# A change to a kernel

A Trainium2 kernel in raw Bass. Each change is traced through the code before it is run; then its result is given, and at the end why.

## The inputs

From the reference program:

~~~python
kernel_name = 'mk_gnn_preln_d4_gnn_r32_ba7d56'
~~~

The reference program's inputs, by name, type and shape:

~~~text
x: float32 [3125, 64]
src: int32 [53125]
dst: int32 [53125]
edge_attr_3: float32 [53125, 3]
edge_attr_64: float32 [53125, 64]
edge_weight: float32 [53125]
L0_gnn_W_self: float32 [64, 64]
L0_gnn_b_self: float32 [64]
L0_gnn_W_neigh: float32 [64, 64]
L0_gnn_b_neigh: float32 [64]
L1_gnn_Wd1: float32 [3, 64]
L1_gnn_bd1: float32 [64]
L1_gnn_g1: float32 [64]
L1_gnn_b1: float32 [64]
L1_gnn_Wd2: float32 [64, 64]
L1_gnn_bd2: float32 [64]
L1_gnn_g2: float32 [64]
L1_gnn_b2: float32 [64]
L1_gnn_W1: float32 [64, 64]
L1_gnn_W2: float32 [64, 64]
L1_gnn_W3: float32 [64, 64]
L2_gnn_u: float32 [16, 64]
L2_gnn_W1: float32 [128, 64]
L2_gnn_b1: float32 [64]
L2_gnn_g1: float32 [64]
L2_gnn_be1: float32 [64]
L2_gnn_W2: float32 [128, 64]
L2_gnn_b2: float32 [64]
L2_gnn_g2: float32 [64]
L2_gnn_be2: float32 [64]
~~~

## The kernel

This version passes the check below. Parts that the changes do not touch are left out, as marked.

~~~python
import numpy as np
import concourse.bass as bass
from concourse import mybir
from contextlib import ExitStack
F32 = mybir.dt.float32
BF16 = mybir.dt.bfloat16
F32R = mybir.dt.float32r
I32 = mybir.dt.int32
U8 = mybir.dt.uint8
U16 = mybir.dt.uint16
U32 = mybir.dt.uint32
ALU = mybir.AluOpType
# ... lines 13 to 49 left out
def build(nc, T, out):
    ctx = ExitStack()
    with ctx:
# ... lines 53 to 55 left out
        def S(name, slot=None):
            key = name if slot is None else f"{name} [{slot}]"
            if key not in sems:
                sems[key] = ctx.enter_context(nc.semaphore(key.replace(" ", "_").strip("]").replace("[", "")))
            return sems[key]
        ring_unit = {
            "L0 msg made": 1, "L1 w2 transposed": 1, "L1 split": 1,
            "L2 pair scanned": 1, "L2 pair transposed": 1, "L2 pair evacuated": 1, "L2 pair stored": 32,
            "damp made": 1, "diff made": 1, "logits made": 1,
            "ea product made": 1, "ea transposed": 1, "eaT copied": 1, "eu made": 1,
            "evacuated": 1, "expd made": 1, "hidden made": 1, "hidden summed": 1,
            "d stored": 16, "in transposed": 1,
            "m evacuated": 1, "m scanned": 1, "m transposed": 1, "neg made": 1,
            "out transposed": 1,
            "s scanned": 1, "scan stored": 16, "scanned": 1,
# ... lines 71 to 73 left out
        def n_chunks(before, n, each=1):
# ... lines 75 to 91 left out
        def n_scanned(layer, n):
            return n_chunks((0, 1, None, 2)[layer], n)
        def n_out_transposed(layer, n):
            return n_chunks((0, 1, None, 2)[layer], n)
        def n_evacuated(layer, n):
            return n_chunks((0, 1, None, 2)[layer], n)
# ... lines 98 to 149 left out
        W = sb("W", [128, 12, 128])
# ... lines 151 to 157 left out
        ident = sb("ident", [128, 128])
        ones = sb("ones", [128, 128])
        upper = sb("upper", [128, 128])
        both = sb("both", [128, 128])
# ... lines 162 to 193 left out
        P = ctx.enter_context(nc.psum_tensor("psum", [128, 8, 512], F32))
# ... lines 195 to 203 left out
        msg = [a(CH) for _ in range(2)]
        x3t = a(2 * 128)
        mlp = [a(2 * CH) for _ in range(2)]
        square = [a(2 * CH), mlp[1]]
        y1 = [a(CH) for _ in range(2)]
        dout = [a(2 * CH) for _ in range(2)]
# ... lines 210 to 217 left out
        dch = [a(CH) for _ in range(3)]
        neg = [a(CH) for _ in range(2)]
        soft = [a(2 * CH) for _ in range(2)]
        val = a(CH)
        wsplit = [a(2 * CH) for _ in range(2)]
        mrun = [a(CH) for _ in range(2)]
        srun = [a(CH) for _ in range(2)]
        orun = [a(CH) for _ in range(2)]
        ostage1 = [a(2 * J * 3 * D).rearrange("p (h j d) -> p h j d", h=2, j=J) for _ in range(2)]
# ... lines 227 to 230 left out
        parts = {2: [kept(NW).rearrange("p (b d) -> p b d", d=D) for _ in range(2)],
                 3: [exact(NW).rearrange("p (b d) -> p b d", d=D) for _ in range(2)]}
        onehot = {2: [*[kept(2 * CH) for _ in range(3)], *[spare_r[:, n * 2 * CH:(n + 1) * 2 * CH] for n in range(2)],
                      ea3_r[:, :], ostage_r[:, :]], 3: [exact(2 * CH) for _ in range(2 * NU)]}
        over_agg, over_h, over_tabs, over_w1n = (take(NSCRATCH + n, rounded) for n in
                                                 (0, NV * 3, NV * 3 + 2 * NW, NV * 3 + 2 * NW + NBP * 2 * D))
        parts[1] = [over_agg(NW).rearrange("p (b d) -> p b d", d=D) for _ in range(2)]
        onehot[1] = [*onehot[2][3:5], over_agg(2 * CH), *[over_h(2 * CH) for _ in range(3)],
                     *[over_tabs(2 * CH) for _ in range(3)], over_w1n(2 * CH)]
        rowb = [spared(CH).bitcast(U16) for _ in range(2)]
        quarter = [spared(3 * CH // 4).bitcast(U8).rearrange("p (q e) -> p q e", q=3) for _ in range(2)]
# ... lines 242 to 279 left out
        def events(i, first=False):
# ... lines 281 to 290 left out
        def _(sp):
# ... lines 292 to 311 left out
            for hf in range(2):
                sp.dma_start(dst_rows[hf * NCH:hf * NCH + 1, 1:CH + 1], T["dst"][hf * B0:hf * B0 + CH].unsqueeze(0)) \
# ... lines 314 to 319 left out
            def load_blocks(done, matrices):
                for sl in halves:
                    for slot, m in matrices:
                        sp.dma_start(W[sl, slot, sl], m).then_inc(S(done), 16)
# ... lines 324 to 329 left out
            sp.dma_start(Wd1[X3:X3 + 1, :, :], T["L1_gnn_bd1"].partition_broadcast(J * 2).unsqueeze(0)) \
                .then_inc(S("weights loaded"), 16)
            for n in range(0, BROWS, 32):
                sp.dma_start(brow[n:n + 1, :, :], T["L1_gnn_bd2"].partition_broadcast(J * 2).unsqueeze(0)) \
# ... lines 334 to 352 left out
            def store_scan(layer, i, k):
                sp.wait_ge(S("evacuated", k), n_evacuated(layer, i + 1))
# ... lines 355 to 404 left out
            def l1_store(i, k):
                sp.wait_ge(S("evacuated", k), n_evacuated(1, i + 1))
# ... lines 407 to 451 left out
            with sp.Fori(0, NIT // 2) as n:
                for slot in range(2):
                    sp.wait_ge(S("L2 pair evacuated", slot), past(n + 1))
# ... lines 455 to 479 left out
        def _(pool):
            pool.memset(ident[:, :], 0.0).then_inc(S("consts begun"), 1)
            pool.memset(upper[:, :], 1.0).then_inc(S("consts begun"), 1)
            pool.iota(iota_i, [[1, 128]], base=0, channel_multiplier=0).then_inc(S("iota made"), 1)
            pool.iota(node_i[:, :], [[128, NB]], base=0, channel_multiplier=1).then_inc(S("iota made"), 1)
            pool.wait_ge(S("consts begun"), 2)
            pool.affine_select(out=ident[:, :], in_=ident[:, :], compare_op=ALU.not_equal, fill=1.0, base=0,
                               pattern=[[-1, 128]], channel_multiplier=1).then_inc(S("ident made"), 1)
            pool.affine_select(out=upper[:, :], in_=upper[:, :], compare_op=ALU.is_ge, fill=0.0, base=0,
                               pattern=[[1, 128]], channel_multiplier=-1).then_inc(S("ident made"), 1)
            for n, name in enumerate(("L1_gnn_bd1", "L1_gnn_g1", "L1_gnn_b1", "L1_gnn_bd2", "L1_gnn_g2", "L1_gnn_b2",
                                      "L2_gnn_b1", "L2_gnn_g1", "L2_gnn_be1", "L2_gnn_b2", "L2_gnn_g2", "L2_gnn_be2")):
                if n in (BD1, BD2):
                    continue
                for hf in range(2):
                    pool.dma_start(cols[halves[hf], n:n + 1], T[name].rearrange("(p a) -> p a", a=1)) \
                        .then_inc(S("columns loaded"), 16)
            def gather_chunk(layer, k, i, out, done):
                for j in range(J):
                    for hf in range(2):
                        pool.indirect_dma_start(
                            out=out[:, j, hf, :], out_offset=None, in_=tab[layer],
                            in_offset=bass.IndirectOffsetOnAxis(
                                ap=idx[:, j, hf * NCH + 2 * i + k:hf * NCH + 2 * i + k + 1].bitcast(U32), axis=0)) \
                            .then_inc(done, 16)
            def first_gathers():
                for n in range(NQ):
                    for m in range(2):
                        for k in range(2):
                            i = n * 2 + m
                            if n:
                                pool.wait_ge(S("L0 msg made", k), past(i - 1))
                            gather_chunk(0, k, i, Gw(k, D, m), S("gathered", 2 * m + k))
            def wide_gathers():
                for g, c in enumerate(FETCHED[1]):
                    pool.wait_ge(S("L1 split", g % 2), past(g // 2))
                    gather_chunk(1, c % 2, c // 2, Gw(g % 2, 2 * D), S("wide gathered", g % 2))
            def last_rows(layer, width):
                scans_stored(pool, layer)
                if layer == 1:
                    pool.wait_ge(S("index parts and w1 stored"), 48)
                    for row, table, n in ((span_row, segs[1], 0), (span_w1, w1tab, 1)):
                        pool.indirect_dma_start(
                            out=row, out_offset=None, in_=table,
                            in_offset=bass.IndirectOffsetOnAxis(ap=spanidx[:, n:n + 1], axis=0)) \
                            .then_inc(S("span rows"), 16)
                for part, r in PARTS.items():
                    for b in range(r.start, r.stop):
                        pool.indirect_dma_start(
                            out=agg[:, b * width:(b + 1) * width], out_offset=None, in_=segs[layer],
                            in_offset=bass.IndirectOffsetOnAxis(ap=rowidx[:, b:b + 1], axis=0)) \
                            .then_inc(S(f"last rows {part}"), 16)
            pool.wait_ge(S("table stored", 0), 32)
            pool.wait_ge(*stage("indices made"))
            first_gathers()
            pool.wait_ge(*stage("rowidx made"))
            pool.wait_ge(S("index parts and w1 stored"), 32)
            last_rows(0, D)
            pool.wait_ge(S("table stored", 1), 48)
            wide_gathers()
            last_rows(1, 3 * D)
            pool.wait_ge(S("table stored", 2), 48)
            for g, c in enumerate(FETCHED[2]):
                if g >= 4:
                    read = FETCHED[2][g - 4]
                    pool.wait_ge(S("hidden summed", read % 2), past(n_same(FETCHED[2], read)))
                gather_chunk(2, c % 2, c // 2, Gw(g % 2, D, g // 2 % 2), S("gathered", g % 4))
            last_rows(2, D)
            pool.wait_ge(S("table stored", 3), 32)
            for g, c in enumerate(FETCHED[3]):
                if g >= 4:
                    pool.wait_ge(S("in transposed", g % 2), n_in_transposed(3, (g - 4) // 2 + 1))
                gather_chunk(3, c % 2, c // 2, Gw(g % 2, D, g // 2 % 2), S("gathered", g % 4))
            last_rows(3, D)
        @block.tensor
        def _(pe):
            def to_channels(src, made, done, part=None, b=0):
                pe.wait_ge(*stage(made))
                for q in PAIRS[part] if part else range(NPAIR):
                    last = nc.tensor.transpose(PF[:, b * 512 + q * 128:b * 512 + (q + 1) * 128],
                                               src[:, 2 * q:2 * q + 2, :].rearrange("p b d -> p (b d)"), ident[:, :])
                last.then_inc(stage_of(done), 1)
            def linear(rhs, b, done, part=None):
                for q in PAIRS[part] if part else range(NPAIR):
# ... lines 564 to 569 stand in the diff
                                               ident[0:NROW, 0:NROW])
                last.then_inc(stage_of(done), 1)
            pe.wait_ge(S("ident made"), 2)
            pe.wait_ge(*stage("src converted"))
            rows_transposed(src_f, J, 7, "indices transposed")
            pe.wait_ge(S("weight rows loaded"), 32)
            rows_transposed(wgt_rows, J, 1, "edge weights transposed")
            pe.wait_ge(S("attr rows loaded"), 32)
            rows_transposed(ea3_rows, NX, 4, "edge attrs transposed")
            pe.wait_ge(*stage("weights ready"))
            for n in range(2):
                last = nc.tensor.transpose(P[:, 0, n * 128:(n + 1) * 128], W[:, WSELF + n, :], ident[:, :])
            last.then_inc(stage_of("L0 weights transposed"), 1)
            pe.wait_ge(*stage("L0 weights copied"))
            to_channels(h, "h0 made b", "h0 transposed")
            pe.wait_ge(*stage("first onehots made"))
            for t in range(HPRE):
                last = nc.tensor.matmul(P[:, 7, 0:NB], one_p[0:HR, t * 128:(t + 1) * 128],
                                        one_b[0:HR, t * NB:(t + 1) * NB], start=(t == 0), stop=True,
                                        skip_group_check=True)
            last.then_inc(stage_of("first hist added"), 1)
            def x3_transposes(m, event=None):
                if event is not None:
                    pe.wait_ge(S("gelu made"), past(event))
                for k in range(2):
                    last = nc.tensor.transpose(P[0:X3, 4, k * 128:(k + 1) * 128],
                                               ea3[:, 2 * m + k, :], ident[:, :])
                last.then_inc(S("x3 transposed"), 1)
            def mlp1_products(m, first=False):
                pe.wait_ge(S("x3 copied"), m + 1)
                if not first:
                    pe.wait_ge(S("norms1 made"), m)
                for k in range(2):
                    last = nc.tensor.matmul(P[:, k, :], x3t[0:X3 + 1, k * 128:(k + 1) * 128],
                                            Wd1[:, :, :].rearrange("p r d -> p (r d)"), start=True, stop=True)
                last.then_inc(S("mlp1 made"), 1)
            def mlp2_products():
                for k in range(2):
                    nc.tensor.matmul(P[:, 2 + k, :], bones[0:BROWS, :], brow3[0:BROWS, :], start=True, stop=True)
                    for j in range(J):
                        last = nc.tensor.matmul(P[:, 2 + k, j * 128:(j + 1) * 128], y1[k][:, j::J], W[:, WD2, :],
                                                start=False, stop=True, skip_group_check=True)
                last.then_inc(S("mlp2 made"), 1)
            def norm_transpose(layer, k):
                for j in range(J):
                    last = nc.tensor.transpose(P[:, 4, j::J],
# ... lines 616 to 623 stand in the diff
            def l0_out(i, k):
                pe.wait_ge(S("scanned", k), n_scanned(0, i + 1))
                pe.wait_ge(S("evacuated", 1 - k), n_evacuated(0, i + k))
                for j in range(J):
                    last = nc.tensor.transpose(P[:, 6, j * 128:(j + 1) * 128], scanb[k][:, j::J], ident[:, :])
                last.then_inc(S("out transposed", k), 1)
            def l0_hist(i):
                pe.wait_ge(S("onehots made"), i + 1)
                for t in range(HSTEP):
                    last = nc.tensor.matmul(P[:, 7, 0:NB], one_p[0:HR, t * 128:(t + 1) * 128],
                                            one_b[0:HR, t * NB:(t + 1) * NB], start=False, stop=True,
                                            skip_group_check=True)
                last.then_inc(S("hist added"), 1)
            def l0_body(i, first=False, more=True):
                g = events(i, first)
                if more:
                    x3_transposes(i + 1, g)
# ... lines 641 to 646 stand in the diff
                if more:
                    mlp1_products(i + 1)
                pe.wait_ge(S("gelu made"), past(g + 1))
                norm_transpose(0, 1)
                if not first:
                    l0_out(i - 1, 1)
                pe.wait_ge(S("gelu made"), past(g + 2))
# ... lines 654 to 659 stand in the diff
                    norm_transpose(1, 1)
# ... lines 661 to 666 stand in the diff
            mlp1_products(0, first=True)
            l0_body(0, first=True)
            for i in range(1, NIT - 1):
                l0_body(i)
            l0_body(NIT - 1, more=False)
            l0_out(NIT - 1, 1)
            pe.wait_ge(*stage("counts copied"))
            nc.tensor.matmul(P[:, 7, 64:64 + NB], upper[:, :], small[:, 0, 0:NB], start=True, stop=True)
            nc.tensor.matmul(P[:, 7, 96:96 + NB], ones[:, :], small[:, 0, 0:NB], start=True, stop=True) \
                .then_inc(stage_of("prefix made"), 1)
            mlp2_products()
            pe.wait_ge(S("norms2 made"), past(NIT))
            for k in range(2):
                pe.wait_ge(S("gelu made"), past(events(NIT) + k))
                norm_transpose(1, k)
            pe.wait_ge(*stage("span parts made"))
            nc.tensor.matmul(P[:, 7, 128:130], ones[:, :], small[:, 7, 0:2], start=True, stop=True) \
                .then_inc(stage_of("span parts summed"), 1)
            pe.wait_ge(*stage("rows indexed"))
            pe.wait_ge(S("gelu made"), past(events(NIT) + 2))
            pe.wait_ge(S("later weights loaded"), 16 * 16)
            linear(W[:, WSELF_T, :], 4, "self made")
            def l0_neighbours(part):
                to_channels(tmp, f"L0 merged {part}", f"agg0 transposed {part}", part)
                pe.wait_ge(*stage(f"agg0T copied {part}"))
                pe.wait_ge(*stage("x self added"))
                linear(W[:, WNEIGH_T, :], 4, f"neigh made {part}", part)
            def l1_tables(part):
                to_channels(h, f"h1 made {part}", f"h1 transposed {part}", part)
                pe.wait_ge(*stage(f"h1T copied {part}"))
                linear(W[:, W2, :], 4, f"w2 made {part}", part)
                linear(W[:, W3, :], 0, f"w3 made {part}", part)
            l0_neighbours("a")
            l0_neighbours("b")
            l1_tables("a")
            l0_neighbours("c")
            l1_tables("b")
            l1_tables("c")
            for part in PARTS:
                pe.wait_ge(*stage(f"w2 copied {part}"))
                linear(W[:, W1, :], 4, f"w1 made {part}", part)
            pe.wait_ge(*stage("w3 copied c"))
            pe.wait_ge(*stage("w1 copied c"))
            def l1_out_m(i, k):
                pe.wait_ge(S("m scanned", k), past(i + 1))
                pe.wait_ge(S("m evacuated", 1 - k), past(i + k))
                for j in range(J):
                    last = nc.tensor.transpose(P[:, 2, j * 128:(j + 1) * 128], mrun[k][:, j::J], ident[:, :])
                last.then_inc(S("m transposed", k), 1)
            def l1_out(i, k):
                pe.wait_ge(S("scanned", k), n_scanned(1, i + 1))
                pe.wait_ge(S("evacuated", 1 - k), n_evacuated(1, i + k))
                for n, run in enumerate((srun[k], orun[k])):
                    for j in range(J):
                        last = nc.tensor.transpose(P[:, 3 + n, j * 128:(j + 1) * 128], run[:, j::J], ident[:, :])
                last.then_inc(S("out transposed", k), 1)
            def l1_logits(c):
                k = c % 2
                pe.wait_ge(S("diff made", 1 - k), past(c // 2 + k))
                if c in FETCHED[1]:
                    g = FETCHED[1].index(c)
                    pe.wait_ge(S("L1 split", g % 2), past(g // 2 + 1))
                    for j in range(J):
                        last = nc.tensor.transpose(P[:, 0, j::J], wsplit[g % 2][:, j * 128:(j + 1) * 128], ident[:, :])
                else:
                    m = MULTIPLIED[1].index(c)
                    pe.wait_ge(S("L1 quarters picked", 1), m + 1)
                    last = nc.tensor.matmul(P[:, 0, :], W[:, W2NEG, :], rows[m % 2], start=True, stop=True)
                last.then_inc(S("L1 w2 transposed", k), 1)
            def l1_values(c):
                k = c % 2
                pe.wait_ge(S("d loaded", c % 3), 16 * (c // 3 + 1))
                pe.wait_ge(S("eu made", 1 - k), past(c // 2 + k))
                nc.tensor.matmul(P[:, 1, :], ident[:, :], dch[c % 3], start=True, stop=True)
                if c in FETCHED[1]:
                    g = FETCHED[1].index(c)
                    for j in range(J):
                        last = nc.tensor.matmul(P[:, 1, j::J], wsplit[g % 2][:, CH + j * 128:CH + (j + 1) * 128],
                                                ident[:, :], start=False, stop=True, skip_group_check=True)
                else:
                    last = nc.tensor.matmul(P[:, 1, :], W[:, W3, :], rows[MULTIPLIED[1].index(c) % 2], start=False,
                                            stop=True, skip_group_check=True)
# ... lines 749 to 783 left out
            pe.wait_ge(S("evacuated", 1), n_evacuated(1, NIT))
            for part in PARTS:
                to_channels(h, f"h2 made {part}", f"h2 transposed {part}", part)
                pe.wait_ge(*stage(f"h2T copied {part}"))
                linear(W[:, W1A, :], 4, f"w1a made {part}", part)
            pe.wait_ge(*stage("w1a copied c"))
            def multiply(layer, m, hf, bank):
# ... lines 791 to 793 left out
                for u in range(NU):
# ... lines 795 to 798 left out
                    for t in range(2):
                        b = 4 * u + 2 * t
                        for n in range(len(parts[layer]) if b < NB else 0):
                            last = nc.tensor.matmul(P[:, bank + t, :],
# ... lines 803 to 809 left out
            def ea_transposes(c):
# ... lines 811 to 813 left out
                for j in range(J):
                    last = nc.tensor.transpose(P[:, k, j::J], ea_ring[c % 2][:, j, :, :].rearrange("p h d -> p (h d)"),
                                               ident[:, :])
                last.then_inc(S("ea transposed", k), 1)
            def l2_chunk(c):
# ... lines 819 to 823 left out
                nc.tensor.matmul(P[:, 2 + k, :], W[:, W1B, :], eaT[k][:, :], start=True, stop=True) \
                    .then_inc(S("ea product made", k), 1)
                if c in FETCHED[2]:
                    g = FETCHED[2].index(c)
                    pe.wait_ge(S("gathered", g % 4), n_gathered(2, g // 4 + 1))
                    for j in range(J):
                        last = nc.tensor.matmul(P[:, 2 + k, j::J], pair(g % 2, g // 2 % 2, j), ident[:, :],
                                                start=False, stop=True, skip_group_check=True)
# ... lines 832 to 846 left out
            with pe.Fori(0, NIT // 2) as n:
                for slot in range(2):
                    pe.wait_ge(S("L2 pair scanned", slot), past(n + 1))
                    pe.wait_ge(S("L2 pair evacuated", slot), past(n))
                    for k in range(2):
                        for j in range(J):
                            last = nc.tensor.transpose(P[:, 2 * slot + k, j * 128:(j + 1) * 128],
                                                       wide[slot][:, k * CH + j:(k + 1) * CH:J], ident[:, :])
                    last.then_inc(S("L2 pair transposed", slot), 1)
            for slot in range(2):
                pe.wait_ge(S("L2 pair evacuated", slot), past(NIT // 2))
            pe.wait_ge(*stage("edge bn ready"))
            for q in range(4):
                w = min(512, NPAIR * 128 - q * 512)
                nc.tensor.matmul(P[:, 4 + q, 0:w], W[:, W2A, :], hT[:, q * 512:q * 512 + w], start=True, stop=True)
            for part, banks in (("a", (0,)), ("b", (1,)), ("c", (2, 3))):
                to_channels(tmp, f"L2 merged {part}", f"agg2 transposed {part}", part)
                pe.wait_ge(*stage(f"agg2T copied {part}"))
                for q in banks:
                    w = min(512, NPAIR * 128 - q * 512)
                    last = nc.tensor.matmul(P[:, 4 + q, 0:w], W[:, W2B, :], agg[:, q * 512:q * 512 + w],
                                            start=False, stop=True, skip_group_check=True)
# ... lines 869 to 871 left out
            for part in LAST_PARTS:
                pe.wait_ge(*stage(f"z activated {part}"))
                for q in LAST_PAIRS[part]:
                    last = nc.tensor.transpose(PF[:, q * 128:(q + 1) * 128], agg[:, q * 128:(q + 1) * 128],
                                               ident[:, :])
                last.then_inc(stage_of(f"z transposed {part}"), 1)
            def l3_out(i, k):
                pe.wait_ge(S("scanned", k), n_scanned(3, i + 1))
                pe.wait_ge(S("evacuated", k), n_evacuated(3, i))
                for j in range(J):
                    last = nc.tensor.transpose(P[:, 6 + k, j * 128:(j + 1) * 128], scanb[k][:, j::J], ident[:, :])
                last.then_inc(S("out transposed", k), 1)
            def l3_in(c):
                g = FETCHED[3].index(c)
                pe.wait_ge(S("gathered", g % 4), n_gathered(3, g // 4 + 1, g % 4))
                if g >= 2:
                    before = FETCHED[3][g - 2]
                    pe.wait_ge(S("scanned", before % 2), n_scanned(3, before // 2 + 1))
                for j in range(J):
                    last = nc.tensor.transpose(P[:, 4 + g % 2, j::J], pair(g % 2, g // 2 % 2, j), ident[:, :])
# ... lines 892 to 905 left out
        def _(act):
# ... lines 907 to 909 left out
            def evacuate(layer, i, k, bank):
                act.wait_ge(S("out transposed", k), n_out_transposed(layer, i + 1))
                act.wait_ge(S("scan stored", k), n_scan_stored(layer, i))
                nc.scalar.activation(ostage[k][:, :, :, :].rearrange("p h j d -> p j h d"),
                                     P[:, bank, :].rearrange("p (j h d) -> p j h d", h=2, d=D), ACT.Copy) \
                    .then_inc(S("evacuated", k), 1)
# ... lines 916 to 923 left out
            copy(W[:, WSELF_T:WNEIGH_T + 1, :].rearrange("p a d -> p (a d)"), P[:, 0, 0:256],
# ... lines 925 to 976 left out
            def copy_nodes(dst, bank, need, done, part, scale=1.0):
                r = PARTS[part]
                copy(dst[:, r, :], PF[:, bank * 512:bank * 512 + NV].rearrange("p (b d) -> p b d", d=D)[:, r, :],
# ... lines 980 to 999 left out
            def l1_evacuate_m(i, k):
                act.wait_ge(S("m transposed", k), past(i + 1))
                act.wait_ge(S("scan stored", k), n_scan_stored(1, i))
                l1_evacuate_run(i, k, 0).then_inc(S("m evacuated", k), 1)
            def l1_evacuate(i, k):
# ... lines 1005 to 1007 left out
                last.then_inc(S("evacuated", k), 1)
            def l1_negate(c):
                i, k = c // 2, c % 2
                act.wait_ge(S("m scanned", k), past(i))
# ... lines 1012 to 1100 left out
            def first_quarter(layer, m, hf, bank):
# ... lines 1102 to 1105 left out
                nc.scalar.activation(rows[m % 2][halves[hf], :], P[0:64, bank, :], ACT.Copy) \
# ... lines 1107 to 1137 left out
            def l2_evacuate(n, slot):
                act.wait_ge(S("L2 pair transposed", slot), past(n + 1))
                act.wait_ge(S("L2 pair stored", slot), past(n, 32))
                nc.scalar.activation(ostage2[slot].rearrange("p h r d -> p r h d"),
                                     PF[:, slot * 2 * CH:(slot + 1) * 2 * CH].rearrange("p (r h d) -> p r h d", h=2, d=D),
                                     ACT.Copy).then_inc(S("L2 pair evacuated", slot), 1)
# ... lines 1144 to 1171 left out
            for m, c in enumerate([None] + MULTIPLIED[3]):
                if m < len(MULTIPLIED[3]):
                    if m >= 2:
                        before = MULTIPLIED[3][m - 2]
                        act.wait_ge(S("scanned", before % 2), n_scanned(3, before // 2 + 1))
# ... lines 1177 to 1184 left out
        def _(dve):
# ... lines 1186 to 1191 left out
            def bc(colmat, r=slice(0, NB)):
                return colmat[:, r].unsqueeze(2).to_broadcast([128, r.stop - r.start, D])
# ... lines 1194 to 1220 left out
            def add_to_x(bank, r=slice(0, NB)):
                step(v.tensor_tensor(x[:, r, :], x[:, r, :],
                                     PF[:, bank * 512:bank * 512 + NV].rearrange("p (b d) -> p b d", d=D)[:, r, :],
# ... lines 1224 to 1227 left out
            for t in (W[:, :, :], Wd1[:, :, :], brow[:, :, :], h[:, NB:NBP, :]):
# ... lines 1229 to 1246 left out
            dve.wait_ge(S("ident made"), 2)
            dve.wait_ge(S("weights loaded"), 16 * 18)
            for m, s in ((Wd1[:, :, :], small[0:X3 + 1, 3, 0:2 * J]),
                         (brow[:, :, :], small[0:BROWS, 5, 0:2 * J]),
                         (W[:, WD2, :].rearrange("p (a d) -> p a d", d=D), small[:, 4, 0:2])):
                step(v.reduce_sum(s, m, axis=AX))
                step(v.tensor_scalar(s, s, 1.0 / D, None, ALU.mult))
                step(v.tensor_tensor(m, m, s.unsqueeze(2).to_broadcast(list(m.shape)), ALU.subtract))
# ... lines 1255 to 1272 left out
            def onehots(first, n):
                for key, dst, w in ((dst_p, one_p, 128), (dst_b, one_b, NB)):
                    last = v.tensor_tensor(dst[0:HR, 0:n * w].rearrange("p (t c) -> p t c", c=w),
                                           key[0:HR, first].unsqueeze(2).to_broadcast([HR, n, w]),
                                           iota_p[0:HR, 0:w].unsqueeze(1).to_broadcast([HR, n, w]), ALU.is_equal)
# ... lines 1278 to 1292 left out
            def norms(layer, n, transposed=None):
# ... lines 1294 to 1309 left out
                v.tensor_tensor(mlp[layer].rearrange("p (r d) -> p r d", d=D),
                                PF[:, layer * 2 * CH:(layer + 1) * 2 * CH].rearrange("p (r d) -> p r d", d=D),
                                rs[:, 1, r].unsqueeze(2).to_broadcast([128, 4 * J, D]), ALU.mult) \
                    .then_inc(S(f"norms{layer + 1} made"), 1)
            def l0_message(n, m, k):
# ... lines 1315 to 1317 left out
                v.tensor_tensor(msg[k].rearrange("p (j h d) -> p j h d", h=2, d=D), Gw(k, D, m),
                                wgt[:, :, :].rearrange("p j (h c) -> p j h c", h=2)[:, :, :, bass.ds(i * 2 + k, 1)]
                                .to_broadcast([128, J, 2, D]), ALU.mult).then_inc(S("L0 msg made", k), 1)
            def l0_scan(i, k):
                dve.wait_ge(S("in transposed", k), n_in_transposed(0, i + 1))
                dve.wait_ge(S("scanned", 1 - k), n_scanned(0, i + k))
                dve.wait_ge(S("out transposed", k), n_out_transposed(0, i))
                v.tensor_tensor_scan(scanb[k][:, :], keep[:, at(i, k)], P[:, 5, :],
                                     scanb[1 - k][:, CH - 1:CH], ALU.mult, ALU.add).then_inc(S("scanned", k), 1)
# ... lines 1327 to 1391 left out
            for hf in halves:
                for hg in halves:
                    step(v.tensor_copy(both[hf, hg], ident[hf, hf]))
            dve.wait_ge(S("later weights loaded"), 16 * 16)
            step(v.tensor_scalar(W[:, W2NEG, :], W[:, W2, :], -1.0, None, ALU.mult))
            for n in range(2):
                step(v.tensor_tensor(x[:, 0:NB, :], x[:, 0:NB, :],
                                     bias0[:, n, :].unsqueeze(1).to_broadcast([128, NB, D]), ALU.add))
# ... lines 1400 to 1403 left out
            def spans_merged(layer, factor):
# ... lines 1405 to 1407 left out
                step(v.tensor_tensor(tmp[:, 0:NB, :], tail[:, 0:D].unsqueeze(1).to_broadcast([128, NB, D]), bc(spanf),
# ... lines 1409 to 1438 left out
            def pick(layer, m, hf, bank):
                dve.wait_ge(S(f"L{layer} quarters loaded", m % 2), 32 * (m // 2 + 1))
                dve.wait_ge(S(f"L{layer} first quarter copied", hf), m + 1)
                for q in range(1, 4):
                    picked = v.copy_predicated(rows[m % 2][halves[hf], :], quarter[m % 2][halves[hf], q - 1, :],
                                               P[halves[q % 2], bank + q // 2, :])
# ... lines 1445 to 1461 left out
            def l1_max(c):
# ... lines 1463 to 1471 left out
                v.tensor_tensor_scan(mrun[k], neg[k], logits, mrun[1 - k][:, CH - 1:CH], ALU.add, ALU.max) \
                    .then_inc(S("m scanned", k), 1)
                dve.wait_ge(S("m scanned", k), past(i + 1))
                dve.wait_ge(S("scanned", k), n_scanned(1, i))
# ... lines 1476 to 1478 left out
            def l1_sums(c):
# ... lines 1480 to 1482 left out
                dve.wait_ge(S("scanned", 1 - k), n_scanned(1, i + k))
# ... lines 1484 to 1487 left out
                v.tensor_tensor_scan(srun[k], damp, num, srun[1 - k][:, CH - 1:CH],
                                     ALU.mult, ALU.add).then_inc(S("s scanned", k), 1)
# ... lines 1490 to 1492 left out
                dve.wait_ge(S("s scanned", k), past(i + 1))
                v.tensor_tensor_scan(orun[k], damp, val, orun[1 - k][:, CH - 1:CH],
                                     ALU.mult, ALU.add).then_inc(S("scanned", k), 1)
# ... lines 1496 to 1503 left out
            def twice(vector):
                return vector.unsqueeze(1).to_broadcast([128, 2, D])
# ... lines 1506 to 1523 left out
            step(v.tensor_tensor(tmp[:, 0:NB, :], span_max.unsqueeze(1).to_broadcast([128, NB, D]), bc(span[:, :]),
# ... lines 1525 to 1582 left out
            def l2_scans(n):
                for slot in range(2):
                    i = n * 2 + slot
                    dve.wait_ge(S("edges activated"), i + 1)
                    dve.wait_ge(S("L2 pair scanned", 1 - slot), past(n + slot))
                    dve.wait_ge(S("L2 pair transposed", slot), past(n))
                    v.tensor_tensor_scan(wide[slot][:, :], keep[:, bass.ds(i * (2 * CH), 2 * CH)],
                                         arena[:, bass.ds(i * (2 * CH), 2 * CH)], wide[1 - slot][:, 2 * CH - 1:2 * CH],
                                         ALU.mult, ALU.add).then_inc(S("L2 pair scanned", slot), 1)
# ... lines 1592 to 1596 left out
            for slot in range(2):
                dve.wait_ge(S("L2 pair scanned", slot), past(NIT // 2))
# ... lines 1599 to 1623 left out
            def l3_scan(c):
# ... lines 1625 to 1633 left out
                dve.wait_ge(S("scanned", 1 - k), n_scanned(3, i + k))
                dve.wait_ge(S("out transposed", k), n_out_transposed(3, i))
                v.tensor_tensor_scan(scanb[k][:, :], keep[:, at(i, k)], made,
                                     scanb[1 - k][:, CH - 1:CH], ALU.mult, ALU.add).then_inc(S("scanned", k), 1)
# ... lines 1638 to 1675 left out
~~~

## The check

Each version is built for the chip and then run in the instruction-level simulator with its race detector on. The run must end, and the outputs must be finite and agree with the reference within bounds. A version can fail by a data race, a semaphore race, a deadlock, NaN or inf, wrong values, a read of memory that it has not written, or a refusal by the build. The simulator fills memory that was never written with NaN and refuses most reads of bytes that still belong to an earlier tile.

## Change 1, to the kernel above

~~~diff
--- before.py
+++ after.py
@@ -564,6 +564,10 @@
                     last = nc.tensor.matmul(PF[:, b * 512 + q * 128:b * 512 + (q + 1) * 128],
                                             hT[:, q * 128:(q + 1) * 128], rhs, start=True, stop=True)
                 last.then_inc(stage_of(done), 1)
+            def keep_busy(n, bank):
+                for _ in range(n):
+                    nc.tensor.matmul(P[:, bank, 0:256], ident[:, :], ident[:, :].unsqueeze(1).to_broadcast([128, 2, 128]),
+                                     start=True, stop=True, skip_group_check=True)
             def rows_transposed(rows, n, bank, done):
                 for t in range(n):
                     last = nc.tensor.transpose(P[:, bank + t // 4, t % 4 * NROW:(t % 4 + 1) * NROW], rows[:, t::n],
@@ -616,8 +620,10 @@
                                                mlp[layer][:, k * CH + j * 128:k * CH + (j + 1) * 128], ident[:, :])
                 last.then_inc(S("norm transposed"), 1)
             def l0_in(i, k):
+                pe.wait_ge(S("scanned", 1 - k), n_scanned(0, i + k))
+                if k == 0:
+                    keep_busy(2, 5)
                 pe.wait_ge(S("L0 msg made", k), past(i + 1))
-                pe.wait_ge(S("scanned", 1 - k), n_scanned(0, i + k))
                 for j in range(J):
                     last = nc.tensor.transpose(P[:, 5, j::J], msg[k][:, j * 128:(j + 1) * 128], ident[:, :])
                 last.then_inc(S("in transposed", k), 1)
@@ -641,6 +647,7 @@
                     pe.wait_ge(S("x3 copied"), i + 2)
                 else:
                     pe.wait_ge(S("gelu made"), past(g))
+                keep_busy(4, 4)
                 pe.wait_ge(S("norms1 made"), i + 1)
                 norm_transpose(0, 0)
                 l0_in(i, 0)
@@ -654,6 +661,8 @@
                 if not first:
                     pe.wait_ge(S("norms2 made"), past(i))
                     norm_transpose(1, 0)
+                pe.wait_ge(S("evacuated", 1), n_evacuated(0, i))
+                keep_busy(6, 6)
                 l0_in(i, 1)
                 if not first:
                     pe.wait_ge(S("gelu made"), past(g + 3))
@@ -661,6 +670,7 @@
                 if more:
                     mlp2_products()
                 l0_hist(i)
+                keep_busy(2, 6)
                 l0_out(i, 0)
             pe.wait_ge(*stage("edge attrs copied"))
             x3_transposes(0)
~~~

### Trace

1. The hunks in order.
 - Hunk 1 defines `keep_busy(n, bank)`: n matmuls into `P[:, bank, 0:256]`, stationary `ident`, moving `ident` broadcast to [128, 2, 128], no increment.
 - Hunk 2, `l0_in`: the "scanned" wait moves ahead of the "L0 msg made" wait; for k == 0, two matmuls go to bank 5 between them.
 - Hunk 3, `l0_body`: `keep_busy(4, 4)` after the wait on "x3 copied" (or "gelu made"), before "norms1 made".
 - Hunk 4: a wait on "evacuated" slot 1 at `n_evacuated(0, i)`, then `keep_busy(6, 6)` before `l0_in(i, 1)`.
 - Hunk 5: `keep_busy(2, 6)` after `l0_hist(i)`, before `l0_out(i, 0)`.

2. Operand legality. `ident` is [128, 128] F32, filled by Pool; PE waits "ident made" >= 2 before its first transpose. The moving operand has 256 columns and the output 256 fp32 = 1 KiB, inside a 2 KiB bank. Step 0 in a later free dim leaves the partitions in dim 0. The passing code already uses `ident` as both stationary and moving operand. Shapes agree: 2*128 = 256. Legal.

3. Bank 5, hunk 2. Writers: `l0_in` transposes. Reader: `l0_scan`, DVE, which increments "scanned"[k]. At i=0, k=0 the wait is "scanned"[1] at `n_scanned(0, 0)`, nothing earlier read bank 5 in this loop. At i=1, k=0 it is "scanned"[1] for 1 scan, meaning scan (0,1) finished reading bank 5. The matmuls follow that wait, and the transposes follow in PE order. Could (0,0)'s scan still read? Scan (0,1) waits on "scanned"[0], so it is done. Before the loop, banks 4 and up held edge attrs: `rows_transposed(ea3_rows, NX, 4, ...)` may fill banks 4 and 5; PE waits "edge attrs copied" before `x3_transposes(0)`. Closed by that line.

4. Swapped waits: both must still pass before the transposes; "scanned"(i-1, 1) depends on "in transposed"[1] of i-1, which PE issued earlier. "L0 msg made" does not depend on anything PE does later in either order. No new cycle.

5. Bank 4, hunk 3. Writers: `x3_transposes` and `norm_transpose` (both layers). With more, "x3 copied" >= i+2 shows the x3 transposes of i+1 were copied out of bank 4. PE's `norm_transpose(0, 0)` then writes bank 4 after "norms1 made". Is an earlier bank-4 reader still live? `x3_transposes(i+1, g)` itself waits "gelu made" at past(g) before writing bank 4, and the copy came later. Bank 4 is free at `keep_busy(4, 4)`. For the last trip "gelu made" past(g) covers the same previous reader. The matmuls write, then the full `P[:, 4, j::J]` transposes overwrite 512 columns. No data is held there between. Closes.

6. Bank 6, hunk 4. Writers: `l0_out`; reader: ACT `evacuate`. Order in trip i: `l0_out(i-1, 1)` appears earlier in body i, before "gelu made" past(g+2). New wait: "evacuated"[1] at `n_evacuated(0, i)`, that is evacuations (0..i-1, 1). At i=0 it counts zero. At i=1 it needs evacuation (0,1), whose transposes `l0_out(0,1)` were issued in body 1 just above. So (i-1,1) has been read, and (i-1,0) earlier, because `l0_out(i-1,1)` waited "evacuated"[0] at `n_evacuated(0, i)`. Bank 6 is idle.

7. Could hunk 4's wait deadlock? ACT's evacuate (i-1, 1) needs "out transposed"[1] and "scan stored"[1]. ACT runs in order; its position among the gelus is in left-out lines. If ACT issued evacuate (i-1,1) after a gelu or copy that needs PE work placed after this wait, such as `l0_in(i,1)` → scan, `norm_transpose(1,1)` or mlp2, PE would hang. The original next need for that evacuation is `l0_out(i, 0)`: "evacuated"[1] at `n_evacuated(0, i)`, the same value, at the end of the body. Between the two points PE issues `l0_in(i,1)`, `norm_transpose(1,1)`, `mlp2_products`, `l0_hist`. For non-first trips, PE waits past(g+3) before `norm_transpose(1,1)`; whether ACT's gelu g+3 precedes the evacuation does not matter for a hang, since that gelu follows norm transposes already issued. The printed lines show no such cycle; the ACT order is unseen.

8. Hunk 5. At `keep_busy(2, 6)` bank 6 is untouched since hunk 4, evacuated; `l0_out(i,0)` then waits and overwrites all 512 columns. The previous reader is closed by hunk 4's wait. At i=0 bank 6 could hold edge attrs, closed by "edge attrs copied".

9. Accumulation: start=True clears bits of banks 4, 5, 6 only; the running groups are in 7 (hist) and 2–3. Untouched.

10. Forecast: the riskiest access is `keep_busy(6, 6)`, ordered by the new "evacuated" wait. The remaining doubt is ACT's unseen order. A pass is expected.

Verdict before the run: it passes the check (chance of passing: 85 in 100).

### Result

The version passed the check. It also gave the right result on a Trainium2 chip.

## Why change 1 passed

A near version failed with a data race:

~~~text
PsumBankConflict: PSUM bank conflict (core 0): PE WRITE(psum) and the earlier DVE READ(psum) both use PSUM bank 7, partitions 0-31, and nothing orders them: the earlier instruction is DVE instruction #92 and engine PE is only synchronized with DVE instructions through #88.
Prior Instruction I-16703 : DVE TensorTensor out=[dt.bfloat16@arena_set+21878:[[53248, 125], [1, 400]]] in=[dt.float32@arena_set+9371:[[26624, 125], [1, 16], [0, 25]], dt.float32@psum_set+3840:[[4096, 125], [0, 16], [1, 25]]] op=AluOpType.is_equal  update:S[onehots_made]++1
[cut]
~~~

From that version to this one:

~~~diff
--- before.py
+++ after.py
@@ -565,7 +565,7 @@
                                             hT[:, q * 128:(q + 1) * 128], rhs, start=True, stop=True)
                 last.then_inc(stage_of(done), 1)
-            def keep_busy(n, first):
+            def keep_busy(n, bank):
                 for _ in range(n):
-                    nc.tensor.matmul(P[:, 7, first:first + 224], ident[:, :], W[:, 0:4, :].rearrange("p n d -> p (n d)")[:, 0:224],
+                    nc.tensor.matmul(P[:, bank, 0:256], ident[:, :], ident[:, :].unsqueeze(1).to_broadcast([128, 2, 128]),
                                      start=True, stop=True, skip_group_check=True)
             def rows_transposed(rows, n, bank, done):
@@ -621,6 +621,8 @@
                 last.then_inc(S("norm transposed"), 1)
             def l0_in(i, k):
+                pe.wait_ge(S("scanned", 1 - k), n_scanned(0, i + k))
+                if k == 0:
+                    keep_busy(2, 5)
                 pe.wait_ge(S("L0 msg made", k), past(i + 1))
-                pe.wait_ge(S("scanned", 1 - k), n_scanned(0, i + k))
                 for j in range(J):
                     last = nc.tensor.transpose(P[:, 5, j::J], msg[k][:, j * 128:(j + 1) * 128], ident[:, :])
@@ -646,8 +648,7 @@
                 else:
                     pe.wait_ge(S("gelu made"), past(g))
-                keep_busy(4, 32)
+                keep_busy(4, 4)
                 pe.wait_ge(S("norms1 made"), i + 1)
                 norm_transpose(0, 0)
-                keep_busy(2, 32)
                 l0_in(i, 0)
                 if more:
@@ -661,5 +662,6 @@
                     pe.wait_ge(S("norms2 made"), past(i))
                     norm_transpose(1, 0)
-                keep_busy(7, 32)
+                pe.wait_ge(S("evacuated", 1), n_evacuated(0, i))
+                keep_busy(6, 6)
                 l0_in(i, 1)
                 if not first:
@@ -669,5 +671,5 @@
                     mlp2_products()
                 l0_hist(i)
-                keep_busy(2, 32)
+                keep_busy(2, 6)
                 l0_out(i, 0)
             pe.wait_ge(*stage("edge attrs copied"))
~~~

The filler matmuls overwrite PSUM, so each must come after the last reader of its bank. The tightest place is `keep_busy(6, 6)`: bank 6 is read by ACT's `evacuate`, and `l0_out(i - 1, 1)` wrote it shortly before. The added `pe.wait_ge(S("evacuated", 1), n_evacuated(0, i))` orders the filler after that read. For bank 5 at k == 0, the moved wait on `S("scanned", 1 - k)` now stands ahead of `keep_busy(2, 5)`, so the previous scan has read `P[:, 5, :]`. For bank 4, "x3 copied" or "gelu made" precedes the filler.

The near version put all fillers in bank 7, columns 32 to 255. The message names PE's write and a DVE `is_equal` that reads bank 7 from `psum_set+3840` and increments `onehots_made`. PE was synchronized with DVE only through #88; the reader was #92. Disjoint columns do not help: the PSUM page of the Trainium skill says to guard by bank and quadrant, not by address. In bank 7 the printed PE wait on that reader is `pe.wait_ge(S("onehots made"), i + 1)` in `l0_hist`, which protects the histogram matmuls in the passing kernel; the near fillers before it had no such cover. Likely one of those is the writer; the message does not print the PE instruction.

The trace in hindsight. The forecast was right. Steps 5 and 6 decided it, with step 3 for bank 5.

Step 9 holds: the fillers write banks 4, 5 and 6 only, and the printed running groups are in bank 7 (`l0_hist`) and banks 2 and 3 (`mlp2_products`).

Step 3 guessed that edge attrs "may fill banks 4 and 5", resting on left-out sizes; steps 3, 5 and 8 lean on the unprinted copies behind "edge attrs copied", "x3 copied" and "gelu made". Step 7 left ACT's order open; the pass settles in the simulator that the earlier "evacuated" wait makes no cycle, and the chip run gave the right result.

To carry over. When filler matmuls are added on PE, check for each target bank that a wait already passed covers its last reader and its last writer on DVE or ACT, counting by bank and quadrant even where the columns differ.
